# A change to a kernel

A Trainium2 kernel in raw Bass. Each change is traced through the code before it is run; then its result is given, and at the end why.

## The inputs

From the reference program:

~~~python
kernel_name = 'mk_decoder_preln_d1_seqx_r2_241b6b'
~~~

The reference program's inputs, by name, type and shape:

~~~text
x: float32 [8, 224, 512]
ctx_1024: float32 [8, 750, 512]
L0_attn_mask: int32 [2, 1024]
L0_attn_q_w: float32 [512, 512]
L0_attn_q_b: float32 [512]
L0_attn_k_w: float32 [512, 512]
L0_attn_k_b: float32 [512]
L0_attn_v_w: float32 [512, 512]
L0_attn_v_b: float32 [512]
L0_attn_out_w: float32 [512, 512]
L0_attn_out_b: float32 [512]
L0_xattn_Wq: float32 [512, 512]
L0_xattn_bq: float32 [512]
L0_xattn_Wkv: float32 [512, 1024]
L0_xattn_bkv: float32 [1024]
L0_xattn_Wo: float32 [512, 512]
L0_xattn_bo: float32 [512]
L0_ffn_Wr: float32 [8, 512]
L0_ffn_br: float32 [8]
L0_ffn_Wl1: float32 [8, 512, 2048]
L0_ffn_bl1: float32 [8, 2048]
L0_ffn_Wl2: float32 [8, 1024, 512]
L0_ffn_bl2: float32 [8, 512]
L0_ffn_biases_N: float32 [8]
~~~

## The kernel

This version passes the check below. Parts that the changes do not touch are left out, as marked.

~~~python
from contextlib import ExitStack
import numpy as np
import concourse.bass as bass
from concourse import mybir
F32 = mybir.dt.float32
F32R = mybir.dt.float32r
I32 = mybir.dt.int32
U32 = mybir.dt.uint32
ALU = mybir.AluOpType
ACT = mybir.ActivationFunctionType
AX = mybir.AxisListType
P = 128
BANK = 512
B, S, D = 8, 224, 512
CTX = 750
KT = D // P
HEADS, DH = 16, 32
GROUPS = HEADS // 4
QR = S // 2
CR = CTX // 6
TOK = B * S
# ... lines 22 to 25 left out
DMA = 16
# ... lines 27 to 32 left out
def as_f32(ap):
    return ap.bitcast(F32)
# ... lines 35 to 40 left out
class Core:
    def __init__(self, nc, sems, clears=False):
        self.nc = nc
        self.stack = ExitStack()
        self.lasting = sems
        self.sems = sems.semaphores
# ... lines 47 to 50 left out
    def __exit__(self, *a):
        if self.clears:
            self.nc.clear_and_free_semaphores(self.sems)
# ... lines 54 to 56 left out
    def sb(self, name, shape, dt=F32):
        return self.stack.enter_context(self.nc.sbuf_tensor(name, shape, dt))
    def bank(self, name):
        return self.stack.enter_context(self.nc.psum_tensor(name, [P, BANK], F32))
    def sem(self, name):
        self.sems.append(self.nc.alloc_semaphore(name=name))
        return self.sems[-1]
EXPERTS, HID = 8, 1024
TILES = TOK // QR
STEP_ROWS = P
MOST_STEPS = -(-TOK // STEP_ROWS)
FIRST_TILES = 12
FIRST_STEPS = 3
FIRST_ROWS = FIRST_STEPS * STEP_ROWS
SPOTS = EXPERTS * MOST_STEPS + 1
LOOPS = (2 * TOK + FIRST_ROWS + EXPERTS * (STEP_ROWS - 1)) // STEP_ROWS // 2
MOE_STEPS = 2 * LOOPS + 4
PAIRS_AT = 2 * MOE_STEPS + 1
# ... lines 75 to 88 stand in the diff
    names = ["wq", "wk", "wv"]
    raw_at = {"wq": 0, "wk": 1, "wv": 0, "wo": 1, "m_wk": 0, "m_wv": 1, "m_wq": 0}
    turn_at, prod_at = {}, {}
    def note(table, *key):
        table[key] = len(table)
    BY_ROWS = ("wq", "wk")
    behind = {("wq", 0, 0): [("wq", 2)], ("wq", 0, 1): [("wq", 3), ("wk", 0)], ("wq", 0, 2): [("wk", 1)], ("wq", 0, 3): [("wk", 2)],
              ("wk", 0, 0): [("wk", 3)], ("wk", 0, 1): [("wv", 0), ("wv", 1)], ("wk", 0, 2): [("wv", 2)], ("wk", 0, 3): [("wv", 3)],
              **{("wq", 1, m): [("wo", m)] for m in range(KT)}}
    def scores_at(ch, t):
        return () if ch < CHUNKS - 1 or t < 2 else (2 * t - 4, 2 * t - 3)
    for kk in range(KT):
        note(turn_at, "h", 0, kk)
    for ch in range(CHUNKS):
        for n in ("wq", "wk"):
            for m in range(KT):
                note(prod_at, n, ch, m)
        for t in range(TT):
            note(prod_at, "wv", ch, t)
            if ch + 1 < CHUNKS:
                note(turn_at, "h", ch + 1, t)
            for hh in scores_at(ch, t):
                note(prod_at, "first", hh)
    with Core(nc, sems) as c:
        grid_and_q = c.sb("z_grid", [ROWS + 4, CTX])
        lin_and_hot = c.sb("z_k_lin", [ROWS + 4, CTX])
        grid, q_rows = grid_and_q[0:ROWS, :], grid_and_q[ROWS:ROWS + 4, 0:S]
        k_lin, k_hot = lin_and_hot[0:ROWS, :], lin_and_hot[ROWS:ROWS + 4, :]
# ... lines 117 to 121 left out
        w_hi = {n: c.sb(f"p_{n}_hi", [P, KT, D], F32R) for n in names}
        w_lo = {n: c.sb(f"p_{n}_lo", [P, KT, D], F32R) for n in names}
        for n in ("wk", "wv", "wo", "wq"):
            key = n if n == "wo" else "m_" + n
# ... lines 126 to 133 stand in the diff
        b_col = c.sb("p_b_col", [P, 2, KT])
        bn = c.sb("p_bn", [QR, TT, 6])
        mv = c.sb("p_mv", [QR, TT, 2])
        veps = c.sb("p_veps", [QR, TT])
        std = c.sb("p_std", [QR, TT])
        rstd = c.sb("p_rstd", [QR, TT])
        shift = c.sb("p_shift", [QR, TT])
        t_bank = [c.bank(f"p_t_bank{i}") for i in range(TB)]
        o_bank = [c.bank(f"p_o_bank{i}") for i in range(OB)]
# ... lines 143 to 150 stand in the diff
        w_first_loaded = c.sem("p_w_first_loaded")
        x_loaded = [c.sem(f"p_x_loaded{i}") for i in range(2)]
        ctx_loaded = c.sem("p_ctx_loaded")
        chi_ready = c.sem("p_chi_ready")
# ... lines 155 to 167 left out
        ohi_ready = c.sem("p_ohi_ready")
        o_free = c.sem("p_o_free")
        t_stored = [c.sem(f"p_t_stored{i}") for i in range(RING)]
        v_stored = [c.sem(f"p_v_stored{i}") for i in range(VR)]
# ... lines 172 to 177 left out
        turn = c.sem("p_turn")
        def h_count(ch, t):
            return TT * (ch - 1) + 2 + t + 1 if ch else t // 2 + 1
# ... lines 181 to 184 left out
        ROW_STEPS = 12
        with nc.Block() as block:
            @block.sync
            def _(sp):
                def load_w(n):
# ... lines 190 to 198 stand in the diff
                    i = ring_of(n, ch, m) % RING
                    sp.wait_ge(o_free, prod_at[n, ch, m] + 1)
                    sp.sem_inc(turn, 1)
                    for part, tile in enumerate((t_hi, t_lo)):
                        sp.dma_start((q if n == "wq" else k)[m, part, :, N * ch:N * ch + N], as_f32(tile[:, i, :])).then_inc(t_stored[i], DMA)
                def store_v(ch, t):
                    sp.wait_ge(o_free, prod_at["wv", ch, t] + 1)
                    sp.sem_inc(turn, 1)
                    r0 = N * ch + QR * t
                    sp.dma_start(v[r0:r0 + QR, :], v_sb[:, t % VR, :]).then_inc(v_stored[t % VR], DMA)
                def load_first():
                    for n in ("m_wv", "m_wq"):
                        sp.wait_ge(w_ready[n], KT)
                    sp.sem_inc(turn, 1)
                    for r, (q_part, k_part) in enumerate(zip(QUERY_PARTS, KEY_PARTS)):
                        rows = slice(DH * r, DH * r + DH)
                        for tile, dram, part in ((first_qk[0], q, q_part), (first_qk[1], k, k_part)):
                            sp.dma_start(as_f32(tile[rows, :, :]), dram[0, part, :, 0:S].rearrange("(h p) t -> p h t", p=DH)).then_inc(first_loaded, DMA)
# ... lines 217 to 224 stand in the diff
                                 allow_slow_non_contiguous=True).then_inc(bias_loaded, DMA)
                sp.dma_start(v_bias[:, :], biases["wv"].partition_broadcast(P)).then_inc(bias_loaded, DMA)
                load_w_behind("wv", "wq")
                for ch in range(CHUNKS):
                    for m in range(KT):
                        store_t("wq", ch, m)
                    if ch == 0:
                        load_w_behind("wo", "wk")
                    if ch == 1:
                        load_w_behind("m_wv", "wo")
                    for m in range(KT):
                        store_t("wk", ch, m)
                    if ch == 0:
                        load_w_behind("m_wk", "wv")
                    if ch == 1:
                        sp.wait_ge(w_ready["m_wk"], KT)
                        sp.sem_inc(turn, 1)
                        load_w("m_wq")
                    if ch == CHUNKS - 1:
                        load_first()
                    for t in range(TT):
                        store_v(ch, t)
                sp.wait_ge(first_loaded, 6 * DMA)
                for i in range(RING):
                    sp.wait_ge(t_stored[i], len(range(i, 2 * CHUNKS * KT, RING)) * 2 * DMA)
                for i in range(VR):
                    sp.wait_ge(v_stored[i], CHUNKS * TT // VR * DMA)
            @block.gpsimd
            def _(pool):
                done = [0]
                def then(instruction):
                    done[0] += 1
                    instruction.then_inc(grid_step, 1)
                    pool.wait_ge(grid_step, done[0])
                def load_x(ch):
                    if ch >= 2:
# ... lines 261 to 270 stand in the diff
                for at, n, key, sign in KEY_RUNS:
                    then(pool.iota(grid[:, at:at + n], pattern=[[sign, n]], base=sign * (key - SHIFT), channel_multiplier=0, allow_small_or_imprecise_dtypes=True))
                    then(pool.memset(k_lin[:, at:at + n], -float(sign)))
                then(pool.iota(number[:, :], pattern=[[0, 1]], base=0, channel_multiplier=1))
                then(pool.memset(slopes[:, :], slope(HEADS - 1)))
                for hd in reversed(range(HEADS - 1)):
                    then(pool.affine_select(out=slopes[:, :], in_=slopes[:, :], compare_op=ALU.is_ge, fill=slope(hd), base=-4 * (hd + 1),
                                            pattern=[[0, 1]], channel_multiplier=1))
                pool.sem_inc(grid_ready, 1)
                then(pool.iota(q_rows[:, :], pattern=[[1, S]], base=0, channel_multiplier=0, allow_small_or_imprecise_dtypes=True))
                then(pool.affine_select(out=q_rows[:, :], in_=q_rows[:, :], compare_op=ALU.is_ge, fill=1.0, base=1, pattern=[[0, S]], channel_multiplier=-1))
                for hh in range(4):
                    pool.dma_start(q_rows_out[:, hh, :], q_rows[:, :]).then_inc(qrows_stored, DMA)
                then(pool.memset(k_hot[:, :], 0.0))
                for hh in range(4):
                    for fill in (1.0, 0.0):
                        then(pool.affine_select(out=k_hot[:, :], in_=k_hot[:, :], compare_op=ALU.not_equal, fill=fill, base=-hh,
                                                pattern=[[0, CTX]], channel_multiplier=1))
                        if fill:
                            pool.dma_start(k_hot_out[:, hh, :], k_hot[:, :]).then_inc(krows_stored, DMA)
                            pool.wait_ge(krows_stored, (hh + 1) * DMA)
                    if hh == 1:
                        load_x(2)
                load_x(3)
                pool.dma_start(c_in[:, :, :], ctx[0]).then_inc(ctx_loaded, DMA)
                pool.wait_ge(row_step, ROW_STEPS)
                pool.sem_inc(turn, 1)
                pool.dma_start(k_lin_out.rearrange("g h r c -> (g h r) c"), grid[:, :]).then_inc(krows_stored, DMA)
                pool.wait_ge(krows_stored, 5 * DMA)
                pool.wait_ge(qrows_stored, 4 * DMA)
            @block.tensor
            def _(pe):
# ... lines 303 to 313 left out
                        pe.wait_ge(t_split, n - TB + 1)
                    return t_bank[n % TB]
                def bank_for_products(*key):
                    n = prod_at[key]
# ... lines 318 to 325 stand in the diff
                            pe.wait_ge(h_act_ready, t // 2 + 1)
                        for kk in range(KT):
                            last = pe.transpose(t_bank[kk][:, QR * t:QR * t + QR], xh[:, 0, t, P * kk:P * kk + P], ident[0:QR, 0:QR])
                            if t == TT - 1:
                                last.then_inc(t_ready, 1)
                def turn_h(ch, kk):
                    bank = bank_for_turn("h", ch, kk)
                    for t in range(TT):
                        if kk == 0:
                            pe.wait_ge(h_ready, h_count(ch, t))
                        last = pe.transpose(bank[:, QR * t:QR * t + QR], xh[:, ch % 2, t, P * kk:P * kk + P], ident[0:QR, 0:QR])
                    last.then_inc(t_ready, 1)
                def project(n, ch, m):
                    bank = bank_for_products(n, ch, m)
# ... lines 340 to 349 stand in the diff
                    if n == "wv":
                        cols = slice(QR * m, QR * m + QR)
                        products(bank[0:QR, :], [(hT_hi[:, i, kk, cols], hT_lo[:, i, kk, cols], w_hi[n][:, kk, :], w_lo[n][:, kk, :])
                                                 for kk in range(KT)], splits).then_inc(o_ready, 1)
# ... lines 354 to 362 stand in the diff
                        pe.wait_ge(first_loaded, 6 * DMA)
                    rows = slice(0, 3 * DH)
                    for t in range(2):
                        last = pe.matmul(bank[0:QR, S * t:S * t + S], first_qk[0][rows, hh, QR * t:QR * t + QR], first_qk[1][rows, hh, :],
                                         start=(t == 0), stop=True, skip_group_check=True)
                    last.then_inc(o_ready, 1)
                for ch in range(CHUNKS):
                    for n in ("wq", "wk"):
                        for m in range(KT):
                            project(n, ch, m)
                    for t in range(TT):
                        project("wv", ch, t)
                        if ch + 1 < CHUNKS:
# ... lines 376 to 379 left out
                pe.wait_ge(o_free, n - OB + 1)
                for _ in range(8):
                    pe.matmul(o_bank[n % OB][:, :], w_hi["wv"][:, 0, 0:P], w_hi["wv"][:, 0, :], start=True, stop=True)
            @block.scalar
            def _(act):
                def turned(key, hi, width, scale=1.0):
                    n = turn_at[key]
# ... lines 387 to 403 stand in the diff
                    act.wait_ge(ve_done, ch + 2)
                    act.activation(std[:, :], veps[:, :], ACT.Sqrt).then_inc(std_done, 1)
                def root_half(i):
                    part = slice(TT // 2 * i, TT // 2 * i + TT // 2)
                    act.wait_ge(ve_done, i + 1)
                    act.activation(std[:, part], veps[:, part], ACT.Sqrt).then_inc(std_done, 1)
                def hidden_half(i):
                    t = 2 * i + 1
                    row = xh[:, 0, t, :]
                    act.wait_ge(shift_done, i + 1)
                    act.activation(row, row, ACT.Identity, bias=shift[:, t:t + 1], scale=rstd[:, t:t + 1]).then_inc(h_act_ready, 1)
                def block_hi(n, ch, m):
                    u, at = prod_at[n, ch, m], ring_of(n, ch, m)
                    if at >= RING:
                        act.wait_ge(t_stored[at % RING], at // RING * 2 * DMA)
                    act.wait_ge(o_ready, u + 1)
                    act.activation(t_hi[:, at % RING, :], o_bank[u % OB][:, 0:N], ACT.Identity, bias=b_col[:, names.index(n), m:m + 1]).then_inc(ohi_ready, 1)
# ... lines 421 to 428 stand in the diff
                act.wait_ge(bias_loaded, 5 * DMA)
                for j, (col, scale) in enumerate(((b_col[:, 0, :], QSCALE), (b_col[:, 1, :], 1.0), (m_b_col[:, 0, :], 1.0), (m_b_col[:, 1, :], QSCALE))):
                    act.activation(col, b_raw[:, j, :], ACT.Copy, scale=scale).then_inc(bcol_ready, 1)
                act.wait_ge(bcol_ready, 4)
                for ch in range(CHUNKS):
                    for m in range(KT):
                        for part in behind.get(("wq", ch, m), ()):
                            weight_hi(*part)
                        block_hi("wq", ch, m)
                    for m in range(KT):
# ... lines 439 to 445 stand in the diff
                    for t in range(TT):
                        if ch + 1 < CHUNKS:
                            hidden_hi(ch + 1, t)
                        else:
                            ctx_hi(t)
            @block.vector
            def _(dve):
# ... lines 453 to 457 left out
                def turned_lo(key, lo, hi, width, scale=1.0):
                    n = turn_at[key]
                    dve.wait_ge(thi_ready, n + 1)
                    dve.scalar_tensor_tensor(lo, t_bank[n % TB][:, 0:width], scale, as_f32(hi), ALU.mult, ALU.subtract).then_inc(t_split, 1)
                def weight_lo(n, part):
                    dve.wait_ge(whi_ready[n], part + 1)
                    dve.scalar_tensor_tensor(w_lo[n][:, part, :], w_raw[:, raw_at[n], part, :], QSCALE if n in ("wq", "m_wq") else 1.0, as_f32(w_hi[n][:, part, :]),
                                             ALU.mult, ALU.subtract).then_inc(w_ready[n], 1)
                def hidden_lo(ch, kk):
                    turned_lo(("h", ch, kk), hT_lo[:, ch % 2, kk, :], hT_hi[:, ch % 2, kk, :], N)
                def ctx_lo(kk):
                    dve.wait_ge(chi_ready, kk + 1)
                    dve.tensor_tensor(first_ctx[1][:, kk, :], c_in[:, kk, :], as_f32(first_ctx[0][:, kk, :]), ALU.subtract).then_inc(c_split, 1)
                def moments(ch):
                    dve.wait_ge(x_loaded[ch % 2], (ch + 1) // 2 * DMA)
                    dve.wait_ge(ag_done, TT * ch)
                    dve.wait_ge(h_ready, h_count(ch - 1, TT - 1))
                    for t in range(TT):
                        dve.bn_stats(bn[:, t, :], xh[:, ch % 2, t, :]).then_inc(bn_done, 1)
                    for t in range(TT):
                        dve.wait_ge(bn_done, TT * ch + t + 1)
                        dve.bn_aggr(mv[:, t, :], bn[:, t, :]).then_inc(ag_done, 1)
                    dve.wait_ge(ag_done, TT * (ch + 1))
                    dve.tensor_scalar(veps[:, :], mv[:, :, 1], EPS, None, ALU.add).then_inc(ve_done, 1)
                def hidden(ch):
# ... lines 483 to 485 left out
                    for t in range(TT):
                        row = xh[:, ch % 2, t, :]
                        dve.tensor_scalar(row, row, mv[:, t, 0:1], rstd[:, t:t + 1], ALU.subtract, ALU.mult).then_inc(h_ready, 1)
                def moments_half(i):
                    two = range(TT // 2 * i, TT // 2 * i + TT // 2)
                    dve.wait_ge(x_first_loaded[i], DMA)
                    for t in two:
                        dve.bn_stats(bn[:, t, :], xh[:, 0, t, :]).then_inc(bn_done, 1)
# ... lines 494 to 498 left out
                def hidden_half(i):
                    part, t = slice(TT // 2 * i, TT // 2 * i + TT // 2), 2 * i
                    row = xh[:, 0, t, :]
                    dve.wait_ge(std_done, i + 1)
                    dve.reciprocal(rstd[:, part], std[:, part]).then_inc(rstd_done, 1)
                    dve.wait_ge(rstd_done, i + 1)
                    dve.scalar_tensor_tensor(shift[:, part], mv[:, part, 0], -1.0, rstd[:, part], ALU.mult, ALU.mult).then_inc(shift_done, 1)
                    dve.tensor_scalar(row, row, mv[:, t, 0:1], rstd[:, t:t + 1], ALU.subtract, ALU.mult).then_inc(h_ready, 1)
                def block_lo(n, ch, m):
                    u, at = prod_at[n, ch, m], ring_of(n, ch, m)
                    dve.wait_ge(ohi_ready, at + 1)
                    dve.scalar_tensor_tensor(t_lo[:, at % RING, :], o_bank[u % OB][:, 0:N], b_col[:, names.index(n), m:m + 1], as_f32(t_hi[:, at % RING, :]),
                                             ALU.add, ALU.subtract).then_inc(o_free, 1)
                def key_rows(part):
# ... lines 513 to 518 left out
                    elif part == 1:
# ... lines 520 to 522 left out
                        row_then(dve.tensor_scalar(k_lin[:, :], k_lin[:, :], no_key[:, :], slopes[:, :], ALU.mult, ALU.mult))
                    elif part == 2:
                        row_then(dve.tensor_scalar(grid[:, :], grid[:, :], has_key[:, :], slopes[:, :], ALU.mult, ALU.mult))
                    elif part == 3:
                        row_then(dve.tensor_tensor(k_lin[:, :], k_lin[:, :], grid[:, :], ALU.add))
                    else:
                        row_then(dve.tensor_copy(k_rows, k_lin[:, :]))
                        row_then(dve.scalar_tensor_tensor(k_rows, grid[:, :], is_lo[:, :], k_lin[:, :], ALU.mult, ALU.add))
                def value_rows(ch, t):
                    u, at = prod_at["wv", ch, t], TT * ch + t
                    if at >= VR:
                        dve.wait_ge(v_stored[at % VR], at // VR * DMA)
                    dve.wait_ge(o_ready, u + 1)
                    dve.tensor_tensor(v_sb[:, at % VR, :], o_bank[u % OB][0:QR, :], v_bias[0:QR, :], ALU.add).then_inc(o_free, 1)
                def first_maximum(hh):
                    u = prod_at["first", hh]
                    dve.wait_ge(o_ready, u + 1)
                    dve.tensor_reduce(first_max[:, :, hh], o_bank[u % OB][0:QR, 0:2 * S].rearrange("p (t k) -> p t k", t=2), AX.X, ALU.max).then_inc(o_free, 1)
                moments_half(0)
# ... lines 542 to 549 stand in the diff
                    for m in range(KT):
# ... lines 551 to 556 stand in the diff
                        block_lo("wk", ch, m)
                        if ch:
# ... lines 559 to 567 stand in the diff
                    for t in range(TT):
                        value_rows(ch, t)
# ... lines 570 to 576 stand in the diff
    cleared = sems.enter_context(nc.semaphore("const_cleared"))
    with nc.Block() as block:
        @block.gpsimd
        def _(pool):
            pool.memset(ident[:, :], 0.0).then_inc(cleared, 1)
            pool.wait_ge(cleared, 1)
            pool.affine_select(out=ident[:, :], in_=ident[:, :], compare_op=ALU.not_equal, fill=1.0,
                               base=0, pattern=[[-1, P]], channel_multiplier=1)
def step_parts(first):
    rows = 3 * DH + 4
    return (first[0:rows, 0:4 * S].rearrange("p (h t) -> p h t", h=4),
            first[0:rows, 4 * S:8 * S].rearrange("p (h t) -> p h t", h=4))
def chunk_parts(second):
    n = KT * 4 * CR
    return (second[:, 0:n].rearrange("p (k n) -> p k n", k=KT), second[:, n:2 * n].rearrange("p (k n) -> p k n", k=KT))
def first_parts(first):
    rows = 3 * DH + 8
    return (first[0:rows, 0:4 * S].rearrange("p (h t) -> p h t", h=4),
            first[0:rows, 4 * S:4 * (S + CTX)].rearrange("p (h t) -> p h t", h=4))
def middle_phase(nc, sems, *, x, ctx, middle, biases, q1, k1, v1, k2, v2, q2, x1, k_lin, k_hot, q_rows, first, second, part_max, row_max, ident):
    CT = 4
    CN = CT * CR
    CHUNKS = B * CTX // CN
# ... lines 600 to 606 left out
    RING, VR = 3, 2
# ... lines 608 to 613 left out
    w_hi, w_lo, c_in, b_col = middle
# ... lines 615 to 629 left out
        for hh in range(4):
# ... lines 631 to 650 left out
    for kk in range(KT):
# ... lines 652 to 657 left out
    with Core(nc, sems, clears=True) as c:
# ... lines 659 to 678 left out
        xh = c.sb("m_xh", [QR, 2, D])
# ... lines 680 to 693 left out
        o_bank = [c.bank(f"m_o_bank{i}") for i in range(2)]
# ... lines 695 to 731 left out
        k_stored = [c.sem(f"m_k_stored{i}") for i in range(RING)]
        cv_stored = [c.sem(f"m_cv_stored{i}") for i in range(VR)]
# ... lines 734 to 736 left out
        turn = c.sem("m_turn")
        with nc.Block() as block:
            @block.sync
            def _(sp):
                def load_qk(s):
                    b, g, i = s // GROUPS, s % GROUPS, (s - 1) % SLOTS
                    if s > SLOTS:
                        sp.wait_ge(st_ready, 4 * (s - SLOTS + 1))
                        sp.sem_inc(turn, 1)
# ... lines 746 to 750 left out
                def load_v(s):
                    b, g, i = s // GROUPS, s % GROUPS, s % SLOTS
                    if s >= SLOTS:
                        sp.wait_ge(pv_done, s - SLOTS + 1)
                        sp.sem_inc(turn, 1)
                    sp.dma_start(v_sb[:, i, :, :], v1[S * b:S * b + S, P * g:P * g + P]
                                 .rearrange(rows2, p=QR)).then_inc(v_loaded[i], DMA)
                def store_unit(n):
                    ch, m = unit_of(n)
                    sp.wait_ge(o_free, prod_at["ctx", ch, m] + 1)
                    sp.sem_inc(turn, 1)
                    if m < KT:
                        i = (ch * KT + m) % RING
                        for part, tile in enumerate((kt_hi, kt_lo)):
                            sp.dma_start(k2[m, part, :, CN * ch:CN * ch + CN], as_f32(tile[:, i, :])).then_inc(k_stored[i], DMA)
# ... lines 766 to 770 left out
                def store_x1(b):
                    sp.wait_ge(o_free, prod_at["out", b, 1] + 1)
                    sp.sem_inc(turn, 1)
                    sp.dma_start(x1[S * b:S * b + S, :].rearrange(rows2, p=QR), x_new[:, :, :]).then_inc(x1_stored, DMA)
                def store_q(b):
                    for m in range(KT):
                        sp.wait_ge(o_free, prod_at["q", b, m] + 1)
                        sp.sem_inc(turn, 1)
                        for part, tile in enumerate((qt_hi, qt_lo)):
                            sp.dma_start(q2[m, part, :, S * b:S * b + S], as_f32(tile[:, m, :])).then_inc(q_stored[m], DMA)
                def load_cross(g, tile):
                    tile_q, tile_k = first_parts(tile)
                    for r, (q_part, k_part) in enumerate(zip(QUERY_PARTS, KEY_PARTS)):
                        rows = slice(DH * r, DH * r + DH)
                        for part_of, dram, part, n in ((tile_q, q2, q_part, S), (tile_k, k2, k_part, CTX)):
                            sp.dma_start(as_f32(part_of[rows, :, :]), dram[g, part, :, 0:n].rearrange("(h p) t -> p h t", p=DH)).then_inc(first_loaded[g], DMA)
                    sp.dma_start(as_f32(tile_k[KA:KA + 4, :, :]), k_lin[g].rearrange("h r c -> r h c")).then_inc(first_loaded[g], DMA)
                    sp.dma_start(as_f32(tile_k[KA + 4:KA + 8, :, :]), k_hot).then_inc(first_loaded[g], DMA)
                    sp.dma_start(as_f32(tile_q[KA:KA + 4, :, :]), q_rows).then_inc(first_loaded[g], DMA)
                load_qk(1)
                load_v(0)
                sp.dma_start(v_bias[:, :], biases["wv"].partition_broadcast(P)).then_inc(bias_loaded, DMA)
                load_v(1)
                sp.dma_start(out_bias[:, :], biases["wo"].partition_broadcast(P)).then_inc(bias_loaded, DMA)
                for s in range(STEPS):
# ... lines 796 to 802 left out
                    if s == STEPS - 4:
                        for i in range(RING):
                            sp.wait_ge(k_stored[i], RING * 2 * DMA)
                        for m in range(KT):
                            sp.wait_ge(q_stored[m], 2 * DMA)
                        sp.sem_inc(turn, 1)
                        load_cross(0, first)
                    if s == STEPS - 2:
                        sp.wait_ge(o_ready, prod_at["ctx", CHUNKS - 2, CU - 1] + 1)
                        sp.sem_inc(turn, 1)
# ... lines 813 to 824 left out
                for i in range(RING):
                    sp.wait_ge(k_stored[i], CHUNKS * KT // RING * 2 * DMA)
                for i in range(VR):
                    sp.wait_ge(cv_stored[i], CHUNKS * CT // VR * v_parts * DMA)
# ... lines 829 to 832 left out
            def _(pool):
                def load_ctx(ch):
                    if ch > 1:
                        pool.wait_ge(c_split, KT * (ch - 1))
                        pool.sem_inc(turn, 1)
                    pool.dma_start(c_in[:, :, :], ctx[ch]).then_inc(ctx_loaded, DMA)
                def load_x(b):
                    if b:
                        pool.wait_ge(t_ready, turn_at["h", b - 1, KT - 1] + 1)
                        pool.sem_inc(turn, 1)
                    pool.dma_start(xh[:, :, :], x[S * b:S * b + S, :].rearrange(rows2, p=QR)).then_inc(x_loaded, DMA)
# ... lines 844 to 847 left out
                def split_o(s):
# ... lines 849 to 854 left out
                    pool.tensor_tensor(o_split[:, 1, g, :], o_f[:, :], as_f32(o_split[:, 0, g, :]), ALU.subtract).then_inc(osplit_ready, 1)
# ... lines 856 to 871 left out
                pool.sem_inc(turn, 1)
# ... lines 873 to 892 left out
            def _(pe):
# ... lines 894 to 901 left out
                def bank_for_turn(*key):
                    n = turn_at[key]
                    if n >= 2:
                        old = turns[n - 2]
# ... lines 906 to 1130 left out
            def _(dve):
# ... lines 1132 to 1171 left out
                def moments(b):
                    dve.wait_ge(o_free, prod_at["out", b, 1] + 1)
                    for t in range(2):
                        dve.bn_stats(bn[:, t, :], x_new[:, t, :]).then_inc(bn_done, 1)
                    for t in range(2):
                        dve.wait_ge(bn_done, 2 * b + t + 1)
                        dve.bn_aggr(mv[:, t, :], bn[:, t, :]).then_inc(ag_done, 1)
# ... lines 1179 to 1245 left out
def cross_phase(nc, sems, *, q, k, v, x1, k_lin, k_hot, q_rows, first, second, third, w_out, b_out, w_route, b_route, choice_bias, x2, h_out, own_rows, first_h, routing, places, experts, signals, part_max, w1, w2, ident):
# ... lines 1247 to 1256 left out
    z, pick, mask, before = routing
# ... lines 1258 to 1269 left out
    for hh in range(4):
# ... lines 1271 to 1273 left out
        for hh in range(4):
# ... lines 1275 to 1297 left out
    with Core(nc, sems) as c:
        LOADED = 2
        (q0, k0), (q1, k1), (q2, k2) = first_parts(first), first_parts(second), first_parts(third)
# ... lines 1301 to 1312 left out
        row_max = c.sb("a_row_max", [QR, 2, 8])
# ... lines 1314 to 1316 left out
        w_raw = rows
        out_bias = c.sb("a_out_bias", [P, D])
        xh = [c.sb("a_xh", [QR, 2, D]), rows[0:QR, 2:4, :]]
# ... lines 1320 to 1359 left out
        w_hi = c.sb("a_w_hi", [P, KT, D], F32R)
        w_lo = c.sb("a_w_lo", [P, KT, D], F32R)
# ... lines 1362 to 1373 left out
        w_loaded = c.sem("a_w_loaded")
# ... lines 1375 to 1379 left out
        whi_ready = c.sem("a_whi_ready")
        w_ready = c.sem("a_w_ready")
# ... lines 1382 to 1400 left out
        turn = c.sem("a_turn")
# ... lines 1402 to 1413 left out
        with nc.Block() as block:
# ... lines 1415 to 1617 left out
            def _(pe):
# ... lines 1619 to 1628 left out
                def keep_clock(bank, n):
                    for _ in range(n):
                        pe.matmul(bank[:, :], w_hi[:, 0, 0:P], w_hi[:, 0, :], start=True, stop=True)
# ... lines 1632 to 1888 left out
            def _(dve):
# ... lines 1890 to 1934 left out
                def moments(b):
                    dve.wait_ge(s_free, s_at["out", b, 1] + 1)
                    for t in range(2):
                        dve.bn_stats(bn[:, t, :], x_new[:, t, :]).then_inc(bn_done, 1)
                    for t in range(2):
                        dve.wait_ge(bn_done, 2 * b + t + 1)
                        dve.bn_aggr(mv[:, t, :], bn[:, t, :]).then_inc(ag_done, 1)
# ... lines 1942 to 2014 left out
                def weights(s, part):
# ... lines 2016 to 2137 left out
def moe_phase(nc, sems, *, routing, places, experts, signals, h, w1, w2, b1, b2, ident, out):
    N = TILES - FIRST_TILES
    TE = [QR, N, EXPERTS]
    HT = HC // P
    z, pick, mask, before = routing
# ... lines 2143 to 2147 left out
    with Core(nc, sems, clears=True) as c:
# ... lines 2149 to 2240 left out
        with nc.Block() as block:
# ... lines 2242 to 2297 left out
            def _(pe):
                def turn(st, slot, uses):
# ... lines 2300 to 2322 left out
                def down(st, q, slot):
# ... lines 2324 to 2327 left out
                    for t in range(HT):
                        first, end = q == 0 and t == 0, q == HCH - 1 and t == HT - 1
# ... lines 2330 to 2355 left out
            def _(act):
                def turn(st, slot):
                    act.wait_ge(t_ready, st + 2)
                    act.activation(xT_hi[:, slot, :, :], t_bank[slot][:, :].rearrange("p (k n) -> p k n", k=KT), ACT.Copy).then_inc(xhi_ready, 1)
# ... lines 2360 to 2363 left out
                def gated_hi(st, q):
                    act.wait_ge(gT_ready, st * HCH + q + 3)
                    act.wait_ge(down_done, st * HCH + q + HCH - 1)
                    act.activation(g_hi[:, q % 2, :, :], g_bank[q % 2][:, 0:HC].rearrange("p (t n) -> p t n", t=HT), ACT.Copy).then_inc(ghi_ready, 1)
                def split_w1(st, q):
                    act.wait_ge(w1_loaded[q], (st + 1) * (2 * DMA))
                    act.wait_ge(up_ready, st * HCH + q + 1)
                    act.activation(w1_hi[q][:, :, :, :], w1_raw[:, q, :, :, :], ACT.Copy).then_inc(w1hi_ready, 1)
                def split_w2(st, q):
                    act.wait_ge(w2_loaded[q], (st + 1) * DMA)
                    act.wait_ge(down_done, st * HCH + q + 1)
                    act.activation(w2_hi[:, q, :, :], w2_raw[:, q, :, :], ACT.Copy).then_inc(w2hi_ready, 1)
# ... lines 2376 to 2387 left out
                def step(st, i, k):
# ... lines 2389 to 2392 left out
                    for q in range(HCH):
# ... lines 2394 to 2410 left out
                        if q == 2:
                            act.wait_ge(b2_loaded[j], use(i, k, 0) * DMA)
                            act.wait_ge(y_row_ready, st * 2 + 2)
                            act.activation(b2_row[:, j, :], b2_row[:, j, :], ACT.Copy, scale=y_weight[:, j:j + 1]).then_inc(b2w_ready, 1)
# ... lines 2415 to 2430 left out
            def _(pool):
                def split_w2(st, q):
                    pool.wait_ge(w2hi_ready, st * HCH + q + 1)
                    pool.tensor_tensor(w2_lo[:, q, :, :], w2_raw[:, q, :, :], as_f32(w2_hi[:, q, :, :]),
                                       ALU.subtract).then_inc(w2_ready, 1)
# ... lines 2436 to 2513 left out
            def _(dve):
                def turn(st, slot):
                    dve.wait_ge(xhi_ready, st + 1)
                    dve.tensor_tensor(xT_lo[:, slot, :, :], t_bank[slot][:, :].rearrange("p (k n) -> p k n", k=KT),
                                      as_f32(xT_hi[:, slot, :, :]), ALU.subtract).then_inc(t_free, 1)
                def split_w1(st, q):
                    dve.wait_ge(w1hi_ready, st * HCH + q + 1)
                    dve.tensor_tensor(w1_lo[q][:, :, :, :], w1_raw[:, q, :, :, :], as_f32(w1_hi[q][:, :, :, :]),
                                      ALU.subtract).then_inc(w1_ready, 1)
# ... lines 2523 to 2532 left out
                def gated_lo(st, q):
                    dve.wait_ge(ghi_ready, st * HCH + q + 1)
                    dve.tensor_tensor(g_lo[:, q % 2, :, :], g_bank[q % 2][:, 0:HC].rearrange("p (t n) -> p t n", t=HT),
                                      as_f32(g_hi[:, q % 2, :, :]), ALU.subtract).then_inc(glo_ready, 1)
# ... lines 2537 to 2540 left out
                def split_w2(q):
                    dve.wait_ge(w2hi_ready, q + 1)
                    dve.tensor_tensor(w2_lo[:, q, :, :], w2_raw[:, q, :, :], as_f32(w2_hi[:, q, :, :]), ALU.subtract).then_inc(w2_ready, 1)
# ... lines 2544 to 2580 left out
                def less_max():
                    then(dve.tensor_reduce(zmax[:, :], z[:, FIRST_TILES:TILES, :], AX.X, ALU.max))
                    dve.tensor_tensor(zs[:, :, :], z[:, FIRST_TILES:TILES, :], over_e(zmax[:, :]), ALU.subtract).then_inc(exp_in, 1)
# ... lines 2584 to 2620 left out
                def weights():
# ... lines 2622 to 2655 left out
def build(nc, d, out):
# ... lines 2657 to 2659 left out
    x, ctx = d["x"].rearrange(flat), d["ctx_1024"]
    q1, k1, q2 = (scratch(n, [GROUPS, 2, P, TOK]) for n in ("q1", "k1", "q2"))
    k2, v2 = scratch("k2", [GROUPS, 2, P, B * CTX]), scratch("v2", [B * CTX, D])
    v1, x1 = (scratch(n, [TOK, D]) for n in ("v1", "x1"))
    k_lin, k_hot, q_rows = scratch("k_lin", [GROUPS, 4, 4, CTX]), scratch("k_hot", [4, 4, CTX]), scratch("q_rows", [4, 4, S])
# ... lines 2665 to 2667 left out
    with Lasting() as sems:
        ident = sems.enter_context(nc.sbuf_tensor("ident", [P, P], F32))
        constants(nc, sems, ident)
        routing = (sems.enter_context(nc.sbuf_tensor("r_z", [QR, TILES, EXPERTS], F32)),
                   [sems.enter_context(nc.sbuf_tensor(f"r_pick{j}", [QR, TILES, EXPERTS], F32)) for j in range(2)],
                   sems.enter_context(nc.sbuf_tensor("r_mask", [QR, TILES, EXPERTS], F32)),
                   sems.enter_context(nc.sbuf_tensor("r_before", [QR, TILES + 1, EXPERTS], F32)))
        row_max = sems.enter_context(nc.sbuf_tensor("m_row_max", [QR, 2, 4], F32))
        part_max = sems.enter_context(nc.sbuf_tensor("part_max", [QR, 2, 4, 2, 2], F32))
        with ExitStack() as three:
            with ExitStack() as early:
                w_raw = early.enter_context(nc.sbuf_tensor("p_w_raw", [P, 2, KT, D], F32))
                xh = early.enter_context(nc.sbuf_tensor("p_xh", [QR, 2, 4, D], F32))
# ... lines 2681 to 2683 left out
            first = three.enter_context(nc.sbuf_tensor("first", [P, 2 * KT * D], F32R))
            second = three.enter_context(nc.sbuf_tensor("second", [P, 2 * KT * D], F32R))
            with ExitStack() as both:
                kept = lambda name, shape, dt=F32: both.enter_context(nc.sbuf_tensor(name, shape, dt))
# ... lines 2688 to 2694 stand in the diff
                middle_phase(nc, sems, x=x, ctx=ctx, ident=ident, middle=middle, q1=q1, k1=k1, v1=v1, k2=k2, v2=v2, q2=q2, x1=x1,
                             part_max=part_max, row_max=row_max, k_lin=k_lin, k_hot=k_hot, q_rows=q_rows, first=first, second=second,
                             biases={"wv": d[c + "bkv"][D:2 * D], "wo": d[a + "out_b"]})
            third = three.enter_context(nc.sbuf_tensor("third", [P, 2 * KT * D], F32R))
# ... lines 2699 to 2705 left out
            with ExitStack() as split:
                w1_hi, w1_lo = {}, {}
                for part, q in ((w1_hi, 0), (w1_lo, 0), (w1_hi, 1), (w1_lo, 1), (w1_hi, 2), (w1_hi, 3), (w1_lo, 2), (w1_lo, 3)):
                    part[q] = split.enter_context(nc.sbuf_tensor(f"e_w1_{'hi' if part is w1_hi else 'lo'}{q}", [P, KT, 2, HC], F32R))
# ... lines 2710 to 2717 left out
            cross_phase(nc, sems, q=q2, k=k2, v=v2, x1=x1, part_max=part_max, k_lin=k_lin, k_hot=k_hot, q_rows=q_rows, first=first, second=second, third=third, w_out=d[c + "Wo"], b_out=d[c + "bo"],
# ... lines 2719 to 2721 left out
            moe_phase(nc, sems, routing=routing, places=places, experts=experts, signals=signals, h=h, ident=ident, out=out,
# ... lines 2723 to 2742 left out
~~~

## The check

Each version is built for the chip and then run in the instruction-level simulator with its race detector on. The run must end, and the outputs must be finite and agree with the reference within bounds. A version can fail by a data race, a semaphore race, a deadlock, NaN or inf, wrong values, a read of memory that it has not written, or a refusal by the build. The simulator fills memory that was never written with NaN and refuses most reads of bytes that still belong to an earlier tile.

## Change 1, to the kernel above

~~~diff
--- before.py
+++ after.py
@@ -75,14 +75,13 @@
 SPOT_AT = PAIRS_AT + 1
 HCH = 4
 HC = HID // HCH
-def opening_phase(nc, sems, *, x, ctx, weights, biases, q, k, v, middle, w_raw, xh, k_lin_out, k_hot_out, q_rows_out, first_qk, first_ctx, first_max, ident):
+def opening_phase(nc, sems, *, x, ctx, weights, biases, q, k, v, middle, w_raw, xh, k_lin_out, k_hot_out, q_rows_out, first_qk, first_ctx, first_max, rings, ident):
     TT = 4
     N = TT * QR
     CHUNKS = TOK // N
     TB, OB = 4, 4
-    WARM = 36
-    EARLY = 2
-    RING, VR = 3, 2
+    WARM, WARM_LAST, WARM_SPLIT = 55, 4, 6
+    RING, VR = 4, 4
     ROWS = 4 * HEADS
     rows_p = "(t p) d -> p t d"
     m_hi, m_lo, c_in, m_b_col = middle
@@ -126,8 +125,7 @@
             w_hi[key], w_lo[key] = m_hi[n], m_lo[n]
         hT_hi = c.sb("p_hT_hi", [P, 2, KT, N], F32R)
         hT_lo = c.sb("p_hT_lo", [P, 2, KT, N], F32R)
-        t_hi = c.sb("p_t_hi", [P, RING, N], F32R)
-        t_lo = c.sb("p_t_lo", [P, RING, N], F32R)
+        t_hi, t_lo = (rings[:, part * RING * N:(part + 1) * RING * N].rearrange("p (r n) -> p r n", r=RING) for part in range(2))
         v_sb = c.sb("p_v_sb", [QR, VR, D])
         v_bias = c.sb("p_v_bias", [P, D])
         b_raw = c.sb("p_b_raw", [P, 4, KT])
@@ -143,8 +141,6 @@
         w_loaded = {n: c.sem(f"p_{n}_loaded") for n in raw_at}
         whi_ready = {n: c.sem(f"p_{n}_hi_ready") for n in raw_at}
         w_ready = {n: c.sem(f"p_{n}_ready") for n in raw_at}
-        w_scaled = c.sem("p_w_scaled")
-        w_early_ready = c.sem("p_w_early_ready")
         shift_done = c.sem("p_shift_done")
         h_act_ready = c.sem("p_h_act_ready")
         x_first_loaded = [c.sem(f"p_x_first_loaded{i}") for i in range(2)]
@@ -190,9 +186,7 @@
                     source = weights[n] if n in names or n == "wo" else weights[n].rearrange("(k p) n -> p k n", p=P)
                     sp.dma_start(w_raw[:, raw_at[n], :, :], source).then_inc(w_loaded[n], DMA)
                 def load_w_behind(n, old):
-                    if old == "wq":
-                        sp.wait_ge(w_early_ready, EARLY)
-                    sp.wait_ge(w_ready[old], KT - EARLY if old == "wq" else KT)
+                    sp.wait_ge(w_ready[old], KT)
                     sp.sem_inc(turn, 1)
                     load_w(n)
                 def store_t(n, ch, m):
@@ -217,8 +211,8 @@
                 for i in range(2):
                     t0 = TT // 2 * i
                     sp.dma_start(xh[:, 0, t0:t0 + TT // 2, :], x[QR * t0:QR * t0 + N // 2, :].rearrange(rows_p, p=QR)).then_inc(x_first_loaded[i], DMA)
-                sp.dma_start(w_raw[:, raw_at["wq"], 0:EARLY, :], weights["wq"][:, 0:EARLY, :]).then_inc(w_first_loaded, DMA)
-                sp.dma_start(w_raw[:, raw_at["wq"], EARLY:KT, :], weights["wq"][:, EARLY:KT, :]).then_inc(w_loaded["wq"], DMA)
+                sp.dma_start(w_raw[:, raw_at["wq"], 0:1, :], weights["wq"][:, 0:1, :]).then_inc(w_first_loaded, DMA)
+                sp.dma_start(w_raw[:, raw_at["wq"], 1:KT, :], weights["wq"][:, 1:KT, :]).then_inc(w_loaded["wq"], DMA)
                 load_w("wk")
                 for j, n in enumerate(("wq", "wk", "m_wk", "m_wq")):
                     sp.dma_start(b_raw[:, j, :], biases[n].rearrange("(m p) -> p m", p=P),
@@ -261,10 +255,6 @@
                         pool.wait_ge(t_ready, turn_at["h", ch - 2, KT - 1] + 1)
                         pool.sem_inc(turn, 1)
                     pool.dma_start(xh[:, ch % 2, :, :], x[N * ch:N * ch + N, :].rearrange(rows_p, p=QR)).then_inc(x_loaded[ch % 2], DMA)
-                for m in range(EARLY):
-                    pool.wait_ge(whi_ready["wq"], m + 1)
-                    pool.wait_ge(w_scaled, m + 1)
-                    pool.tensor_tensor(w_lo["wq"][:, m, :], w_raw[:, raw_at["wq"], m, :], as_f32(w_hi["wq"][:, m, :]), ALU.subtract).then_inc(w_early_ready, 1)
                 pool.wait_ge(w_loaded["wk"], DMA)
                 pool.sem_inc(turn, 1)
                 load_x(1)
@@ -318,8 +308,13 @@
                     if n >= OB:
                         pe.wait_ge(o_free, n - OB + 1)
                     return o_bank[n % OB]
+                def keep_clock(n):
+                    for i in range(n):
+                        pe.transpose(o_bank[OB - 1][:, P * (i % KT):P * (i % KT) + P], ident[:, :], ident[:, :])
                 def turn_first():
                     for t in range(TT):
+                        if t == TT - 1:
+                            keep_clock(WARM_LAST)
                         if t % 2 == 0:
                             pe.wait_ge(h_ready, t // 2 + 1)
                         else:
@@ -340,10 +335,8 @@
                     splits = None
                     if m == 0 and n == "wq":
                         splits = (t_split, [turn_at["h", ch, kk] + 1 for kk in range(KT)])
-                    if ch == 0 and n == "wq" and m < EARLY:
-                        pe.wait_ge(w_early_ready, m + 1)
-                    elif ch == 0 and n in BY_ROWS:
-                        pe.wait_ge(w_ready[n], m + 1 - (EARLY if n == "wq" else 0))
+                    if ch == 0 and n in BY_ROWS:
+                        pe.wait_ge(w_ready[n], m + 1)
                     elif ch == 0 and m == 0:
                         splits = (w_ready[n], [kk + 1 for kk in range(KT)])
                     i = ch % 2
@@ -354,9 +347,9 @@
                     else:
                         products(bank[:, 0:N], [(w_block(w_hi, n, m, kk), w_block(w_lo, n, m, kk), hT_hi[:, i, kk, :], hT_lo[:, i, kk, :])
                                                 for kk in range(KT)], splits).then_inc(o_ready, 1)
-                for i in range(WARM):
-                    pe.transpose(o_bank[OB - 1][:, P * (i % KT):P * (i % KT) + P], ident[:, :], ident[:, :])
+                keep_clock(WARM)
                 turn_first()
+                keep_clock(WARM_SPLIT)
                 def first_scores(hh):
                     bank = bank_for_products("first", hh)
                     if hh == 0:
@@ -387,17 +380,18 @@
                     act.wait_ge(t_ready, n + 1)
                     act.activation(hi, t_bank[n % TB][:, 0:width], ACT.Copy, scale=scale).then_inc(thi_ready, 1)
                 def weight_hi(n, part):
-                    if n == "wq" and part < EARLY:
+                    if (n, part) == ("wq", 0):
                         act.wait_ge(w_first_loaded, DMA)
                     else:
                         act.wait_ge(w_loaded[n], DMA)
                     raw, scale = w_raw[:, raw_at[n], part, :], QSCALE if n in ("wq", "m_wq") else 1.0
                     act.activation(w_hi[n][:, part, :], raw, ACT.Copy, scale=scale).then_inc(whi_ready[n], 1)
-                    if n == "wq" and part < EARLY:
-                        act.activation(raw, raw, ACT.Copy, scale=scale).then_inc(w_scaled, 1)
                 def hidden_hi(ch, kk):
                     turned(("h", ch, kk), hT_hi[:, ch % 2, kk, :], N)
                 def ctx_hi(kk):
+                    if kk == 0:
+                        for i in range(RING):
+                            act.wait_ge(t_stored[i], len(range(i, 2 * CHUNKS * KT, RING)) * 2 * DMA)
                     act.wait_ge(ctx_loaded, DMA)
                     act.activation(first_ctx[0][:, kk, :], c_in[:, kk, :], ACT.Copy).then_inc(chi_ready, 1)
                 def root(ch):
@@ -421,8 +415,8 @@
                 root_half(0)
                 root_half(1)
                 hidden_half(0)
+                hidden_half(1)
                 weight_hi("wq", 0)
-                hidden_half(1)
                 for kk in range(KT):
                     hidden_hi(0, kk)
                 weight_hi("wq", 1)
@@ -439,7 +433,7 @@
                         for part in behind.get(("wk", ch, m), ()):
                             weight_hi(*part)
                         block_hi("wk", ch, m)
-                        if m == 1 and ch + 1 < CHUNKS:
+                        if m == 0 and ch + 1 < CHUNKS:
                             root(ch + 1)
                         if ch:
                             weight_hi(("m_wk", "m_wv", "m_wq")[ch - 1], m)
@@ -542,8 +536,10 @@
                 moments_half(1)
                 hidden_half(0)
                 hidden_half(1)
+                weight_lo("wq", 0)
                 for kk in range(KT):
                     hidden_lo(0, kk)
+                weight_lo("wq", 1)
                 dve.wait_ge(bias_loaded, 5 * DMA)
                 dve.wait_ge(bcol_ready, 4)
                 for ch in range(CHUNKS):
@@ -551,6 +547,8 @@
                         for part in behind.get(("wq", ch, m), ()):
                             weight_lo(*part)
                         block_lo("wq", ch, m)
+                        if m == KT - 1 and ch + 1 < CHUNKS:
+                            moments(ch + 1)
                     for m in range(KT):
                         for part in behind.get(("wk", ch, m), ()):
                             weight_lo(*part)
@@ -559,9 +557,7 @@
                             weight_lo(("m_wk", "m_wv", "m_wq")[ch - 1], m)
                         if ch == 2:
                             key_rows(m)
-                        if m == 0 and ch + 1 < CHUNKS:
-                            moments(ch + 1)
-                        if m == 2 and ch + 1 < CHUNKS:
+                        if m == 1 and ch + 1 < CHUNKS:
                             hidden(ch + 1)
                     if ch == 2:
                         key_rows(KT)
@@ -570,7 +566,8 @@
                         if ch + 1 < CHUNKS:
                             hidden_lo(ch + 1, t)
                         else:
-                            ctx_lo(t)
+                            for kk in ((), (0,), (1,), (2, 3))[t]:
+                                ctx_lo(kk)
                         for hh in scores_at(ch, t):
                             first_maximum(hh)
 def constants(nc, sems, ident):
@@ -2688,7 +2685,7 @@
                 middle = ({n: kept(f"m_{n}_hi", [P, KT, D], F32R) for n in ("wk", "wv", "wo", "wq")},
                           {n: kept(f"m_{n}_lo", [P, KT, D], F32R) for n in ("wk", "wv", "wo", "wq")},
                           kept("m_c_in", [P, KT, 4 * CR]), kept("m_b_col", [P, 2, KT]))
-                opening_phase(nc, sems, x=x, ctx=ctx, ident=ident, middle=middle, w_raw=w_raw, xh=xh, q=q1, k=k1, v=v1, first_qk=step_parts(first), first_ctx=chunk_parts(second), first_max=row_max, k_lin_out=k_lin, k_hot_out=k_hot, q_rows_out=q_rows,
+                opening_phase(nc, sems, x=x, ctx=ctx, ident=ident, middle=middle, w_raw=w_raw, xh=xh, q=q1, k=k1, v=v1, first_qk=step_parts(first), first_ctx=chunk_parts(second), rings=second, first_max=row_max, k_lin_out=k_lin, k_hot_out=k_hot, q_rows_out=q_rows,
                               weights={"wq": d[a + "q_w"], "wk": d[a + "k_w"], "wv": d[a + "v_w"], "wo": d[a + "out_w"],
                                        "m_wk": d[c + "Wkv"][:, 0:D], "m_wv": d[c + "Wkv"][:, D:2 * D], "m_wq": d[c + "Wq"]},
                               biases={"wq": d[a + "q_b"], "wk": d[a + "k_b"], "wv": d[a + "v_b"], "m_wk": d[c + "bkv"][0:D], "m_wq": d[c + "bq"]})
~~~

### Trace

1. The hunks in order.
- `opening_phase` gains `rings`; WARM becomes 55 with WARM_LAST 4 and WARM_SPLIT 6; `EARLY` goes; RING goes 3→4 and VR 2→4.
- `t_hi`, `t_lo` become views of `rings`; semaphores `w_scaled` and `w_early_ready` go.
- `load_w_behind` waits `w_ready[old] >= KT`; the first wq load splits as 0:1 and 1:KT.
- The Pool early split is removed.
- PE gains `keep_clock` on `o_bank[OB - 1]`, and its wq waits become `m + 1`.
- ACT `weight_hi` drops the in-place scaling; `ctx_hi(0)` waits on `t_stored`; `hidden_half(1)` moves up; `root` moves to m == 0.
- DVE gains `weight_lo("wq", 0/1)`; `moments` moves to the end of the wq loop, `hidden` to m == 1; `ctx_lo` is regrouped.
- The call passes `rings=second`.

2. Bounds of the rings. N = 4·112 = 448 and RING·N = 1792, so `t_hi` is columns 0:1792 and `t_lo` 1792:3584 of `second`, which has 2·4·512 = 4096. It is entered before the opening phase, is F32R, and has 128 partitions. The slice-and-rearrange form is the one `chunk_parts` uses on the same tensor. Own storage shrinks by 2·3·448·4 = 10752 bytes and `v_sb` grows by 4096, so space falls.

3. The new alias. `first_ctx = chunk_parts(second)` has n = 4·4·125 = 2000: hi in 0:2000, lo in 2000:4000. Both overlap the rings. Can `ctx_hi(0)` overwrite a ring slot that a store is still reading? It waits for each i on `len(range(i, 32, 4)) * 2 * DMA` = 8·32 = 256. Every `store_t` issues two DMAs of 16 on slot i, and 32 blocks over four slots make eight stores each, so 256 is the exact final total. The Trainium skill's DMA page says the full count is what shows that the data has moved, and here each DMA has finished its reads. DVE's reads of `t_hi` and writes of `t_lo` come before the `o_free` that lets the store issue, so they are covered too. `ctx_lo(kk)` waits `chi_ready >= kk + 1`, raised by ACT after that wait. The alias is ordered.

4. Does that ACT wait close a cycle? SP's last `store_t("wk", 3, 3)` needs `o_free` from `block_lo`, which DVE does before `value_rows` in chunk 3. ACT's `block_hi("wk", 3, 3)` and its weight splits come before the t loop. SP places the stores before `load_first`. DVE's `ctx_lo` then waits only on ACT. No cycle.

5. Ring reuse with RING = 4. `block_hi` at = 4 waits `t_stored[0] >= 32`; at = 17 waits `t_stored[1] >= 128` (four stores: 1, 5, 9, 13); at = 31 waits `t_stored[3] >= 224`. A later store in the slot cannot be issued before that block exists, so no other increment meets the wait. V rows: at = 4 waits 16, at = 15 waits 48, and the final wait is 16//4·16 = 64, which matches four stores per slot.

6. A side duty of the ring: `load_first` reads `q` and `k` back from DRAM, chunk 0. What orders it after those stores? It waits `w_ready["m_wq"] >= 4`; ACT makes m_wq part 3 after `block_hi("wk", 3, 3)`. By then blocks 28 to 31 have waited each slot to 224, so stores 0 to 27 landed, chunk 0 (0 to 7) included. The longer ring still covers it.

7. The wq weights. Part 0 loads under `w_first_loaded`, parts 1 to 3 under `w_loaded["wq"]`; ACT selects the same split by `(n, part) == ("wq", 0)`. `weight_lo` reads raw times QSCALE minus hi, so the unscaled raw is right. Counts: parts 0 and 1 before the chunk loop, 2 behind ("wq",0,0), 3 behind ("wq",0,1), giving `w_ready["wq"]` = 4. PE waits 1, 2, 3, 4 for m = 0..3. PE for m = 2 needs part 2, which DVE makes ahead of `block_lo("wq", 0, 0)`; for m = 3 part 3 comes ahead of `block_lo("wq", 0, 1)`; four output banks let PE run that far. `load_w_behind("wv", "wq")` at 4 comes after both readers of raw slot 0. No reader of the removed semaphores remains in the printed lines.

8. Start order. ACT: roots, `hidden_half(0)`, `hidden_half(1)`, wq 0, four `hidden_hi`, wq 1. DVE: both `hidden_half`, `weight_lo` 0, four `hidden_lo`, `weight_lo` 1. ACT's `hidden_half(1)` needs `shift_done` 2, which DVE raises before its first wait on wq. DVE's wait for wq 0 needs only ACT work that precedes `hidden_hi`. Both queues advance.

9. `keep_clock` writes bank 3 while it has no product: wq m = 3 is its first user and begins after the warm transposes on the same engine. The skill's TensorE page states that matmuls complete in program order, so the `start` product overwrites the junk. The four extra transposes within `turn_first` touch `o_bank`, not `t_bank`, and nobody reads them.

10. Moved `moments(ch + 1)`. In chunk 0 it waits `x_loaded[1] >= 16`; Pool's `load_x(1)` now needs only `w_loaded["wk"]`. In chunk 1 it waits `x_loaded[0] >= 16`; Pool's `load_x(2)` needs the chunk 0 turn. In chunk 2 it waits `x_loaded[1] >= 32`; `load_x(3)` needs the h turn of chunk 1, done in chunk 0's wv loop. Pool waits on `row_step` only after `load_x(3)`, so `key_rows` being later on DVE cannot block it.
Reuse of `veps`: the earlier root ended before `hidden` of that chunk, which takes `rstd` from `std`; its guard before the reciprocal is in lines left out, and that function is unchanged. `mv` is guarded by the `h_ready` wait.

11. `root(ch + 1)` at wk m = 0 waits `ve_done >= ch + 3` (3 for chunk 1: two halves plus one), raised by DVE before its wk loop. DVE's `hidden` at m = 1 follows `block_lo("wk", ch, 1)`, which needs ACT's `block_hi("wk", ch, 1)`, after that root. It cannot stall: root depends on nothing DVE does later.

12. `ctx_lo` groups `(), (0,), (1,), (2, 3)` cover each kk once in order, so `c_split` still reaches 4. `o_free` order stays value rows then maxima, matching `prod_at` for t = 2 (first 0, 1) and t = 3 (first 2, 3).

13. Forecast: no fault followed from the printed lines. The riskiest new access is ACT's write of `first_ctx[0]` over live ring slots, closed by `act.wait_ge(t_stored[i], ...)` at 256 for every slot. Residual doubt lies in the omitted lines, such as `ring_of` and the head of `hidden`. The version should pass.

Verdict before the run: it passes the check (chance of passing: 84 in 100).

### Result

The version failed with a data race.

~~~text
RaceCondition: Single-core race (core 0)
WRITE(second) without proper synchronization with prior op WRITE(p_xh) that updates p_x_loaded1 to 16, but this WRITE only waited on p_x_loaded1 >= 0. The prior op is SDMA packets on SWDGE queue 0 (qPoolDynamic) engines 0,1,2,3,4,5,6,7,8,9,10,11,12,13,14,15 (#0 on engine 0).
Prior Instruction I-295 :  PL DMACopy out=[dt.float32@p_xh_set+2048:[[4096, 112], [512, 4], [1, 512]]] in=[dt.float32@x_set+229376:[[512, 112], [57344, 4], [1, 512]]] queue=qPoolDynamic mode=Copy oob_is_err=True cce_op=AluOpType.bypass single_packet=False ant_dge_precooked=False  update:S[p_x_loaded1]+=16
Current Instruction I-1523 : DVE TensorScalarPtr wait:S[p_ohi_ready]>=1 out=[dt.float32r@second_set+1792:[[4096, 128], [1, 448]]] in=[dt.float32@p_o_bank0_set:[[512, 128], [1, 448]], dt.float32@p_b_col_set:[[8, 128], [1, 1]], dt.float32@second_set:[[4096, 128], [1, 448]]] op0=AluOpType.add reverse0=False op1=AluOpType.subtract reverse1=False apply_transpose=False is_tensor_scalar_addr=False is_scalar_tensor_tensor=True is_tensor_tensor_scan=False negate_second_output=False  update:S[p_o_free]++1
~~~

## Trying a fix

The message pairs Pool's `load_x(1)` write, `p_xh_set+2048`, with DVE's `block_lo("wq", 0, 0)` write, `second_set+1792`, 448 wide. In `build`, `w_raw` and `xh` belong to `early`, which has closed before `first` and `second` are entered on `three`, so those take the same bytes; `w_raw`, `xh`, `first` and `second` are 16384 bytes per partition each. Thus `second` lies over `xh`, and `t_lo` slot 0, columns 1792:2240, meets `xh[:, 1]` from 2048 on. `rings=second` set it off: every slot tramples live activations, so a wait on `p_x_loaded1` alone would cure nothing. The rings need bytes free until their last store. By count, four slots of both do not fit as own storage beside `VR` 4. `c_in` holds no data before Pool's `ctx[0]` load: `t_lo` fits as its columns 0:448, with that load held until the stores end; `t_hi` gets own storage.

~~~diff
--- before.py
+++ after.py
@@ -76,5 +76,5 @@
 HCH = 4
 HC = HID // HCH
-def opening_phase(nc, sems, *, x, ctx, weights, biases, q, k, v, middle, w_raw, xh, k_lin_out, k_hot_out, q_rows_out, first_qk, first_ctx, first_max, rings, ident):
+def opening_phase(nc, sems, *, x, ctx, weights, biases, q, k, v, middle, w_raw, xh, k_lin_out, k_hot_out, q_rows_out, first_qk, first_ctx, first_max, ident):
     TT = 4
     N = TT * QR
@@ -126,5 +126,6 @@
         hT_hi = c.sb("p_hT_hi", [P, 2, KT, N], F32R)
         hT_lo = c.sb("p_hT_lo", [P, 2, KT, N], F32R)
-        t_hi, t_lo = (rings[:, part * RING * N:(part + 1) * RING * N].rearrange("p (r n) -> p r n", r=RING) for part in range(2))
+        t_hi = c.sb("p_t_hi", [P, RING, N], F32R)
+        t_lo = c_in[:, 0:RING, 0:N].bitcast(F32R)
         v_sb = c.sb("p_v_sb", [QR, VR, D])
         v_bias = c.sb("p_v_bias", [P, D])
@@ -283,4 +284,7 @@
                         load_x(2)
                 load_x(3)
+                for i in range(RING):
+                    pool.wait_ge(t_stored[i], len(range(i, 2 * CHUNKS * KT, RING)) * 2 * DMA)
+                pool.sem_inc(turn, 1)
                 pool.dma_start(c_in[:, :, :], ctx[0]).then_inc(ctx_loaded, DMA)
                 pool.wait_ge(row_step, ROW_STEPS)
@@ -390,7 +394,4 @@
                     turned(("h", ch, kk), hT_hi[:, ch % 2, kk, :], N)
                 def ctx_hi(kk):
-                    if kk == 0:
-                        for i in range(RING):
-                            act.wait_ge(t_stored[i], len(range(i, 2 * CHUNKS * KT, RING)) * 2 * DMA)
                     act.wait_ge(ctx_loaded, DMA)
                     act.activation(first_ctx[0][:, kk, :], c_in[:, kk, :], ACT.Copy).then_inc(chi_ready, 1)
@@ -2686,5 +2687,5 @@
                           {n: kept(f"m_{n}_lo", [P, KT, D], F32R) for n in ("wk", "wv", "wo", "wq")},
                           kept("m_c_in", [P, KT, 4 * CR]), kept("m_b_col", [P, 2, KT]))
-                opening_phase(nc, sems, x=x, ctx=ctx, ident=ident, middle=middle, w_raw=w_raw, xh=xh, q=q1, k=k1, v=v1, first_qk=step_parts(first), first_ctx=chunk_parts(second), rings=second, first_max=row_max, k_lin_out=k_lin, k_hot_out=k_hot, q_rows_out=q_rows,
+                opening_phase(nc, sems, x=x, ctx=ctx, ident=ident, middle=middle, w_raw=w_raw, xh=xh, q=q1, k=k1, v=v1, first_qk=step_parts(first), first_ctx=chunk_parts(second), first_max=row_max, k_lin_out=k_lin, k_hot_out=k_hot, q_rows_out=q_rows,
                               weights={"wq": d[a + "q_w"], "wk": d[a + "k_w"], "wv": d[a + "v_w"], "wo": d[a + "out_w"],
                                        "m_wk": d[c + "Wkv"][:, 0:D], "m_wv": d[c + "Wkv"][:, D:2 * D], "m_wq": d[c + "Wq"]},
~~~

No ring slot touches `second` now. Pool waits for 256 on each `t_stored[i]` before loading `c_in`, and the `ctx_loaded` wait carries that to ACT. Pool's wait depends on no later Pool work except the row store, which nothing in the rings needs. `t_hi` takes 7168 bytes and `v_sb` 8192, in all 512 more than the passing version had, which a count of printed tiles likely allows. Risks are the space total, the bitcast view, and a hidden second fault in moved steps. Chance of passing: 77 in 100.

The patched version passed the check.

The run bears out the repair's order and space in the simulator; the patched version was not run on a chip. The patch cures the fault and keeps `RING` 4 and `VR` 4. It gives up an overlap: the `ctx[0]` load and the row store behind it now wait for the last ring store. The forecast's "except the row store" is wrong: Pool's new wait depends on no later Pool work. No run tested the other hunks alone.

## Why change 1 failed

The deciding rule comes from the message: a later write to shared bytes must be ordered after the load's full 16. DVE's wait on `x_loaded[1]`, in `moments(1)`, comes only after all four wq blocks.

Before the change `second` was first written by `ctx_hi`, after ACT's `hidden_hi(3, ...)` had waited on `t_ready` for the final turns of `xh`. A chip would be harmed too, by the code: later `t_lo` slots also lie on chunk 1's x before it is normalised and turned, so one overwrites the other (not run).

The trace in hindsight. Step 2 stopped short. Its sentence "It is entered before the opening phase" is true; it checked the size and type of `second` but not whose bytes they are, and assumed the storage free throughout the phase. The printed `build` passes `xh=xh` to `opening_phase` after `early` has closed, so a shared range was to be suspected. Lines 2681 to 2683 are left out, so that `second` does lie over `xh` rests on the message.

Step 3's "The alias is ordered" covered only rings against `first_ctx`. Step 10 followed every `load_x` into `xh` and never set it beside the rings. Step 13's "no fault followed from the printed lines" passed over that suspicion, and it named the wrong riskiest access.

The counts of 256, 224 and 64, and the storage sums, recount correctly. The patched version keeps the 256 as Pool's wait before the `ctx[0]` load.

To carry over. When a change moves working buffers into a tensor that was entered early for late use, find which closed scope its bytes came from. Then check every tensor of that scope that the phase still reads or loads, column by column.
